# Pre-norm relational graph layer with residual, 64 batches, block products

A Trainium2 kernel in Tile, and a series of changes to it. Each change is traced through the code, then its result is given.

`main_path` goes over the 64 batches twice. The first sweep computes degrees, layer norm and neighbour averages, keeps the left operands and partial sums in DRAM tiles, and adds eight of fifteen block products; the second sweep reloads them through `front2` and `load_sums` and adds the other seven. TensorE multiplies into PSUM, Vector adds the banks into `o` and cuts operands into words, ScalarE copies and scales, and GpSimd forms most left sums in place. In the second sweep four products use operands split into `F32R` words, which take over slots of tags whose earlier tiles have had their last use. Tile derives the semaphores from the accesses and hands a slot on when the earlier tile of its tag has had its last access; `general_path` runs only if `adj` holds values other than 0 and 1.

## The reference

~~~python
import numpy as np
import jax
import jax.numpy as jnp
def _softmax(x, axis=-1):
    return jax.nn.softmax(x, axis=axis)
def _gelu(x):
    return jax.nn.gelu(x, approximate=True)
def _silu(x):
    return jax.nn.silu(x)
def _sigmoid(x):
    return jax.nn.sigmoid(x)
def _layernorm(x, axis=-1, eps=1e-5):
    m = jnp.mean(x, axis=axis, keepdims=True)
    v = jnp.var(x, axis=axis, keepdims=True)
    return (x - m) / jnp.sqrt(v + eps)
def _scatter_add(tgt, idx, src, axis=0):
    return tgt.at[idx].add(src)
def _segment_sum(src, seg, n):
    return jax.ops.segment_sum(src, seg, n)
kernel_name = 'mk_adj_preln_d1_adj_768_5037e4'
def setup_inputs(seed: int = 0):
    np.random.seed(seed)
    _w = jnp.asarray
    def _rec_inputs():
        import jax
        import jax.numpy as jnp
        _gk = jax.random.key(seed)
        x = -0.001003 + 1 * jax.random.normal(jax.random.fold_in(_gk, 1), (64, 256, 768), jnp.float32)
        _a = jax.random.bernoulli(jax.random.fold_in(_gk, 2), 0.015625, (64, 256, 256))
        adj = _a.astype(jnp.int32)
        return x, adj
    x, adj = _rec_inputs()
    def _L0_gnn_setup():
        import jax, jax.numpy as jnp
        import numpy as np
        B, L, H = (8, 256, 768)
        R = 128
        NUM_REL = 80
        NUM_BASE = NUM_REL // 2
        key = jax.random.key(seed)
        ks = jax.random.split(key, 12)
        s = 0.02
        E = jax.random.normal(ks[3], (NUM_REL, R), jnp.float32) * s
        E = E.at[0].set(0.0)
        return {'hidden_states': jax.random.normal(ks[0], (B, L, H), jnp.float32), 'heads': jax.random.randint(ks[1], (B, L, L), 0, 2), 'rels': jax.random.randint(ks[2], (B, L, L), 0, NUM_BASE), 'E': E, 'Wadj': jax.random.normal(ks[4], (H, H), jnp.float32) * s, 'badj': jnp.zeros((H,), jnp.float32), 'Wrev': jax.random.normal(ks[5], (H, H), jnp.float32) * s, 'brev': jnp.zeros((H,), jnp.float32), 'Wself': jax.random.normal(ks[6], (H, H), jnp.float32) * s, 'bself': jnp.zeros((H,), jnp.float32), 'Wr': jax.random.normal(ks[7], (H, R), jnp.float32) * s, 'br': jnp.zeros((H,), jnp.float32), 'Wrr': jax.random.normal(ks[8], (H, R), jnp.float32) * s, 'brr': jnp.zeros((H,), jnp.float32)}
    _L0_gnn_all = _L0_gnn_setup()
    _L0_gnn_in = {k: v for k, v in _L0_gnn_all.items() if k in ('E', 'Wadj', 'badj', 'Wrev', 'brev', 'Wself', 'bself', 'Wr', 'br', 'Wrr', 'brr', )}
    del _L0_gnn_all
    return {
        "x": x,
        "adj": adj,
        "L0_gnn_E": _L0_gnn_in["E"],
        "L0_gnn_Wadj": _L0_gnn_in["Wadj"],
        "L0_gnn_badj": _L0_gnn_in["badj"],
        "L0_gnn_Wrev": _L0_gnn_in["Wrev"],
        "L0_gnn_brev": _L0_gnn_in["brev"],
        "L0_gnn_Wself": _L0_gnn_in["Wself"],
        "L0_gnn_bself": _L0_gnn_in["bself"],
        "L0_gnn_Wr": _L0_gnn_in["Wr"],
        "L0_gnn_br": _L0_gnn_in["br"],
        "L0_gnn_Wrr": _L0_gnn_in["Wrr"],
        "L0_gnn_brr": _L0_gnn_in["brr"],
    }
def reference(x, adj, L0_gnn_E, L0_gnn_Wadj, L0_gnn_badj, L0_gnn_Wrev, L0_gnn_brev, L0_gnn_Wself, L0_gnn_bself, L0_gnn_Wr, L0_gnn_br, L0_gnn_Wrr, L0_gnn_brr):
    import jax
    import jax.numpy as jnp
    def _L0_gnn_ref(hidden_states, heads, rels, E, Wadj, badj, Wrev, brev, Wself, bself, Wr, br, Wrr, brr):
        import jax, jax.numpy as jnp
        import numpy as np
        B, L, H = (8, 256, 768)
        R = 128
        NUM_REL = 80
        NUM_BASE = NUM_REL // 2
        hs = hidden_states
        adj = heads.astype(hs.dtype)
        radj = jnp.swapaxes(adj, 1, 2)
        deg = adj.sum(-1)
        rdeg = radj.sum(-1)
        deg_c = jnp.where(deg > 0, deg, 1.0)
        rdeg_c = jnp.where(rdeg > 0, rdeg, 1.0)
        ctx = jnp.matmul(adj, hs @ Wadj.T + badj) / deg_c[..., None]
        ctx = ctx + jnp.matmul(radj, hs @ Wrev.T + brev) / rdeg_c[..., None]
        ctx = ctx + hs @ Wself.T + bself
        agg = jnp.einsum('bij,bijr->bir', adj, E[rels])
        rel = agg @ Wr.T + br * deg[..., None]
        rr = jnp.swapaxes(rels, 1, 2) + NUM_BASE
        rr = jnp.where(rr > NUM_BASE, rr, 0)
        ragg = jnp.einsum('bij,bijr->bir', radj, E[rr])
        rel = rel + ragg @ Wrr.T + brr * rdeg[..., None]
        return ctx + rel
    h = jnp.maximum(_layernorm(x, axis=-1), 0.0)
    x = x + _L0_gnn_ref(h, adj, adj, L0_gnn_E, L0_gnn_Wadj, L0_gnn_badj, L0_gnn_Wrev, L0_gnn_brev, L0_gnn_Wself, L0_gnn_bself, L0_gnn_Wr, L0_gnn_br, L0_gnn_Wrr, L0_gnn_brr)
    return x
~~~

## The kernel

This version passes the check below.

~~~python
from contextlib import ExitStack
import concourse.bass as bass
import concourse.tile as tile
from concourse import mybir
from concourse.bass import ts
from concourse.masks import make_identity
from concourse._compat import with_exitstack
F32 = mybir.dt.float32
F32R = mybir.dt.float32r
BF16 = mybir.dt.bfloat16
I32 = mybir.dt.int32
AF = mybir.ActivationFunctionType
ALU = mybir.AluOpType
AX = mybir.AxisListType
P = 128
EPS = 1e-5
NMEAN, RSTD, RDEG, RRDEG = 8, 9, 10, 11
FIRST = -4096
STEP = 4096.0
PRODUCTS = {
    5: ("b0+b1", "+10"),
    7: ("a1+a2", "+22"),
    9: ("a0+a2", "+20"),
    15: ("b1+b2", "+11"),
    10: ("b2-a1", "+22 -11"),
    11: ("a1", "-12 +22 +10"),
    2: ("a2+b2", "+21 -01 -22"),
    3: ("a1+b1", "+12 -02 -11"),
    8: ("a1+b0+b1", "+02 -10"),
    6: ("a0+a2+b2", "+01 -20"),
    4: ("b2", "+21 -11 -20"),
    14: ("a0+a1+b0+b1", "-02"),
    12: ("a0+a2+b0+b2", "-01"),
    13: ("a0", "-00 +20 +02"),
    1: ("b0", "-00 +10 +01"),
}
LEFT1 = {
    "b0+b1": ("b0", ALU.add, "b1", "t0"),
    "b2-a1": ("b2", ALU.subtract, "a1", "t1"),
    "a1+b1": ("a1", ALU.add, "b1", "t2"),
    "a1+b0+b1": ("a1+b1", ALU.add, "b0", "b0"),
    "a0+a1+b0+b1": ("a0", ALU.add, "a1+b0+b1", "b1"),
    "a2+b2": ("a2", ALU.add, "b2", "a2"),
}
LEFT2 = {
    "a0+a2": ("a0", ALU.add, "a2", "a0"),
    "a1+a2": ("a1", ALU.add, "a2", "a1"),
    "a0+a2+b2": ("a0+a2", ALU.add, "b2", "a2"),
    "b1+b2": ("b1", ALU.add, "b2", "b1"),
    "a0+a2+b0+b2": ("b0", ALU.add, "a0+a2+b2", "a0+a2"),
}
ROWS = ((0, 1, None), (1, 2, None), (0, None, 2), (0, 2, 0), (1, None, 1), (1, 1, 0))
ORDER1 = (
    (5, "y", None, ((1, 1, 0),)),
    (10, "z", None, ((1, 1, 2),)),
    (8, "y", None, ((1, 1, 2),)),
    (11, "w", None, ((-1, 0, 2),)),
    (14, "y", 2, ((-1, 0, 2),)),
    (3, "w", 1, ((1, 1, 2),)),
    (13, "y", 3, ((-1, 0, 0),)),
    (2, "z", 0, ((1, 0, 1),)),
)
ORDER2 = (
    (7, "v", None, None),
    (9, "x", None, ((1, 0, 0),)),
    (15, "u", None, None),
    (7, "v", None, ((1, 0, 1, 2),)),
    (6, "x", None, ((1, 0, 1),)),
    (15, "u", None, ((1, 1, 1, 2),)),
    (4, "t", None, None),
    (12, "x", 4, ((-1, 1, 1),)),
    (4, "t", None, ((-1, 0, 1), (1, 1, 1))),
    (9, "x", None, None),
    (1, "x", 5, ((-1, 1, 0),)),
)
WORDS = {9: (5, 10), 7: (8, 11), 15: (14, 3), 4: (13, 2)}
LEFT_WORDS = (("x", "t0"), ("a", "a", "t1"), ("adj", "row", "t2"))
@with_exitstack
def kernel_body(
    ctx: ExitStack,
    tc: tile.TileContext,
    x: bass.AP,
    x_t: bass.AP,
    adj: bass.AP,
    e_t: bass.AP,
    wadj_t: bass.AP,
    wrev_t: bass.AP,
    wself_t: bass.AP,
    wr_t: bass.AP,
    wrr_t: bass.AP,
    bias: bass.AP,
    out: bass.AP,
):
    nc = tc.nc
    B, L, H = x.shape
    NREL = e_t.shape[1]
    NBASE = NREL // 2
    C = L // P
    F = H // P
    HO = H // 2
    NB = H // 3
    NROW = 5
    x_v = x.rearrange("b (c p) d -> b p c d", p=P)
    xt_v = x_t.rearrange("b (f p) i -> b p f i", p=P)
    adj_v = adj.rearrange("b (c p) s j -> b p c s j", p=P)
    out_v = out.rearrange("b (c p) d -> b p c d", p=P)
    const = ctx.enter_context(tc.tile_pool(name="const", bufs=1))
    ident = const.tile([P, P], F32, name="ident")
    make_identity(nc, ident)
    ones = const.tile([P, 1], F32, name="ones")
    nc.vector.memset(ones, 1.0)
    half = const.tile([P, C], F32, name="half")
    nc.vector.memset(half, -0.5)
    others = const.tile([P, B], F32, name="others")
    flag = const.tile([1, 1], I32, name="flag")
    def main_path(main: ExitStack):
        pool1 = main.enter_context(tc.tile_pool(name="pool1", bufs=1))
        pool2 = main.enter_context(tc.tile_pool(name="pool2", bufs=2))
        pool3 = main.enter_context(tc.tile_pool(name="pool3", bufs=3))
        dram = main.enter_context(tc.tile_pool(name="dram", bufs=3, space=bass.MemoryType.DRAM))
        kept = main.enter_context(tc.tile_pool(name="kept", bufs=1, space=bass.MemoryType.DRAM))
        ps3 = main.enter_context(tc.tile_pool(name="ps3", bufs=3, space=bass.MemoryType.PSUM))
        ps2 = main.enter_context(tc.tile_pool(name="ps2", bufs=2, space=bass.MemoryType.PSUM))
        ps1 = main.enter_context(tc.tile_pool(name="ps1", bufs=1, space=bass.MemoryType.PSUM))
        W = {n: pool1.tile([P, F, NB], F32, name=f"w{n}") for n in PRODUCTS}
        rows = pool1.tile([P, len(ROWS), NB], F32R, name="rows")
        hilo = pool1.tile([P, 2, C, H], F32R, tag="hilo", name="hilo")
        xT = pool1.tile([P, F, L], F32, tag="xT", name="xT")
        tok = [pool1.tile([P, C, NROW], F32, name=f"tok{i}") for i in range(2)]
        cols = [pool1.tile([P, C, 64], F32, name=f"cols{i}") for i in range(2)]
        def load_weights(products):
            for n in products:
                right = PRODUCTS[n][1]
                k, o = int(right[1]), int(right[2])
                v = (wadj_t, wrev_t, wself_t)[k].rearrange("(f p) o -> p f o", p=P)
                nc.sync.dma_start(W[n], v[:, :, ts(o, NB)])
        single = {right[1:]: n for n, (_, right) in PRODUCTS.items() if len(right) == 3}
        turned = set()
        def turn(n):
            if PRODUCTS[n][1][0] == "-" and n not in turned:
                nc.scalar.activation(W[n], W[n], AF.Copy, scale=-1.0)
                turned.add(n)
        def combine_weights(n, eng):
            first, *others = PRODUCTS[n][1].split()
            if not others:
                turn(n)
            for k, other in enumerate(others):
                m = single[other[1:]]
                turn(m)
                if other[0] == PRODUCTS[m][1][0]:
                    if first[0] == "-" and k == 0:
                        eng.tensor_tensor(W[n], W[m], W[n], op=ALU.subtract)
                    else:
                        eng.tensor_tensor(W[n], W[n], W[m], op=ALU.add)
                else:
                    assert first[0] == "+" or k > 0
                    eng.tensor_tensor(W[n], W[n], W[m], op=ALU.subtract)
        R = {}
        def load_rows():
            sizes = {"full": len(ROWS) * NB, "brow": H, "pick": 2 * P, "eT": NREL}
            work = pool2.tile([P, sum(sizes.values())], F32, tag="X", name="rows_work")
            wr = pool2.tile([P, 2, H], F32, tag="Xs", name="rows_wr")
            at = 0
            for n, size in sizes.items():
                R[n] = work[:, at : at + size]
                at += size
            for k in range(2):
                R[f"wr{k}"] = wr[:, k, :]
            nc.gpsimd.memset(work[:, : at - NREL], 0.0)
            R["full"] = R["full"].rearrange("p (k n) -> p k n", n=NB)
            R["pick"] = R["pick"].rearrange("p (k n) -> p k n", n=P)
            brow = R["brow"]
            nc.sync.dma_start(R["eT"], e_t)
            nc.sync.dma_start(R["wr0"], wr_t)
            nc.sync.dma_start(R["wr1"], wrr_t)
            for q in range(4):
                nc.sync.dma_start(brow[q * 32 : q * 32 + NROW, :], bias)
        def prepare_rows():
            eT, brow, pick = (R[n] for n in ("eT", "brow", "pick"))
            wr = R["wr0"], R["wr1"]
            for k, at in ((0, 1), (1, NBASE + 1)):
                to = pick[:, k, :].rearrange("p (q r) -> p q r", q=4)[:, :, 3 + k]
                nc.scalar.activation(to, eT[:, at : at + 1].to_broadcast([P, 4]), AF.Copy)
            for n in range(2):
                pr = ps2.tile([P, 512], F32, tag="pa", name=f"pr{n}")
                for k in range(2):
                    nc.tensor.matmul(pr[:, :HO], pick[:, k, :], wr[k][:, ts(n, HO)], start=(k == 0), stop=(k == 1))
                nc.vector.tensor_add(brow[:, ts(n, HO)], brow[:, ts(n, HO)], pr[:, :HO])
        def place_rows():
            brow, full = R["brow"], R["full"]
            hi = W[1].bitcast(F32R)
            for c in range(C):
                at = slice(c * 64, (c + 1) * 64)
                for k, (of, plus, minus) in enumerate(ROWS):
                    if of == c and minus is None:
                        nc.scalar.activation(full[at, k, :], brow[at, ts(plus, NB)], AF.Copy)
                    elif of == c and plus is None:
                        nc.scalar.activation(full[at, k, :], brow[at, ts(minus, NB)], AF.Copy, scale=-1.0)
                    elif of == c:
                        nc.gpsimd.tensor_tensor(
                            full[at, k, :], brow[at, ts(plus, NB)], brow[at, ts(minus, NB)], op=ALU.subtract
                        )
            nc.scalar.activation(hi, full, AF.Copy)
            nc.gpsimd.tensor_tensor(rows, full, hi.bitcast(F32), op=ALU.subtract)
            for q in (0, 2):
                at = slice(q * 32, (q + 1) * 32)
                nc.scalar.activation(rows[at], hi[at].bitcast(F32), AF.Copy)
        S = [{} for _ in range(B)]
        def load_x(b):
            s = S[b]
            s["x"] = pool1.tile([P, C, H], F32, tag="x", name=f"x_{b}")
            nc.sync.dma_start(s["x"], x_v[b])
        def load_adj(b):
            s = S[b]
            s["adj"] = pool1.tile([P, C, 2, L], I32, tag="adj", name=f"adj_{b}")
            nc.sync.dma_start(s["adj"], adj_v[b])
        def load_xt(b):
            s = S[b]
            nc.sync.dma_start(xT, xt_v[b])
        def load_sums(b, sweep):
            s = S[b]
            s["o"] = pool2.tile([P, C, H], F32, tag="o", name=f"o{sweep}_{b}")
            nc.sync.dma_start(s["o"], x_v[b] if sweep == 1 else s["sums"])
        def store_sums(b, c, sweep):
            s = S[b]
            if sweep == 1 and "sums" not in s:
                s["sums"] = kept.tile([P, C, H], F32, name=f"sums_{b}")
            to = s["sums"] if sweep == 1 else out_v[b]
            nc.sync.dma_start(to[:, c, :], s["o"][:, c, :])
        def degrees(b):
            s = S[b]
            t = tok[b % 2]
            s["a"] = pool2.tile([P, C, 2, L], F32R, tag="a", name=f"a_{b}")
            s["squares"] = pool2.tile([P, C], F32, tag="squares", name=f"squares_{b}")
            for c in range(C):
                for k in range(2):
                    nc.scalar.activation(s["a"][:, c, k, :], s["adj"][:, c, k, :], AF.Copy, accum_out=t[:, c, 4 - k : 5 - k])
                junk = pool1.tile([P, L], BF16, tag="junk", name=f"junk_{b}_{c}")
                nc.scalar.activation(junk, s["adj"][:, c, 1, :], AF.Square, accum_out=s["squares"][:, c : c + 1])
        def statistics(b):
            s = S[b]
            t, v = tok[b % 2], cols[b % 2]
            stats = pool2.tile([P, C, 2, 6], F32, tag="stats", name=f"stats_{b}")
            for c in range(C):
                for n in range(2):
                    nc.vector.bn_stats(stats[:, c, n, :], s["x"][:, c, ts(n, HO)])
                nc.vector.bn_aggr(v[:, c, NMEAN : RSTD + 1], stats[:, c, :, :])
            nc.vector.tensor_scalar(v[:, :, RSTD], v[:, :, RSTD], EPS, None, op0=ALU.add)
            nc.gpsimd.tensor_tensor(v[:, :, RSTD], v[:, :, RSTD], half, op=ALU.pow)
            nc.vector.tensor_scalar(v[:, :, NMEAN], v[:, :, NMEAN], -1.0, None, op0=ALU.mult)
            rest = pool2.tile([P, C], F32, tag="rest", name=f"rest_{b}")
            nc.vector.scalar_tensor_tensor(
                rest, s["squares"], 1.0, t[:, :, 3], op0=ALU.mult, op1=ALU.subtract, accum_out=others[:, b : b + 1]
            )
            nc.vector.tensor_scalar(t[:, :, 0:2], t[:, :, 3:5], 0.0, None, op0=ALU.is_gt)
            nc.vector.tensor_scalar(v[:, :, RDEG : RRDEG + 1], t[:, :, 3:5], 1.0, None, op0=ALU.max)
            nc.vector.reciprocal(v[:, :, RDEG : RRDEG + 1], v[:, :, RDEG : RRDEG + 1])
            to = v.rearrange("p c (k r) -> p c k r", k=2)[:, :, :, :NROW]
            nc.vector.tensor_copy(to, t.unsqueeze(2).to_broadcast([P, C, 2, NROW]))
        def spread(b):
            s = S[b]
            v = cols[b % 2]
            pt = ps1.tile([P, P], F32, tag="pt", name=f"pt_{b}")
            nc.tensor.transpose(pt, v.rearrange("p c k -> p (c k)"), ident)
            line = pool2.tile([P, P], F32, tag="line", name=f"line_{b}")
            nc.scalar.activation(line, pt, AF.Copy)
            s["tokT"] = pool3.tile([P, P], F32R, tag="tokT", name=f"tokT_{b}")
            nc.scalar.activation(s["tokT"], line, AF.Copy)
            d = dram.tile([4, C, P], F32, tag="d", name=f"d_{b}")
            for c in range(C):
                nc.sync.dma_start(d[:, c, :], line[c * 64 + NMEAN : c * 64 + RRDEG + 1, :])
            s["row"] = pool1.tile([P, 4, L], F32, tag="row", name=f"row_{b}")
            nc.sync.dma_start(
                s["row"].rearrange("p k i -> p (k i)"), d.rearrange("k c p -> (k c p)").partition_broadcast(P)
            )
            s["line"] = kept.tile([P, P], F32, name=f"kept_line_{b}")
            nc.sync.dma_start(s["line"], line)
        def normalise(b, c, last):
            s = S[b]
            v = cols[b % 2]
            rstd = v[:, c, RSTD : RSTD + 1]
            hx, hi, lo = (v[:, c, :] for v in (s["x"], hilo[:, 0], hilo[:, 1]))
            if last:
                nc.vector.scalar_tensor_tensor(lo, hx, rstd, hi.bitcast(F32), op0=ALU.mult, op1=ALU.subtract)
            else:
                nc.scalar.activation(hx, hx, AF.Relu, bias=v[:, c, NMEAN : NMEAN + 1])
                nc.scalar.activation(hi, hx, AF.Copy, scale=rstd)
        def new_left(b, sweep):
            s = S[b]
            third = sweep == 2 and b % 3 == 0 and b > 0
            s["X"] = (pool1 if third else pool2).tile(
                [P, F, 2, L], F32, tag="hilo" if third else "X", name=f"X{sweep}_{b}"
            )
            s["Xs"] = (pool1 if third else pool2).tile([P, F, L], F32, tag="xT" if third else "Xs", name=f"Xs{sweep}_{b}")
            s["L"] = {f"{'ab'[c]}{k}": s["X"][:, :, k, ts(c, P)] for c in range(C) for k in range(2)}
            s["L"] |= {f"{'ab'[c]}2": s["Xs"][:, :, ts(c, P)] for c in range(C)}
        def store_left(b):
            s = S[b]
            for n, many in (("X", 2), ("Xs", 1)):
                s["kept_" + n] = kept.tile([P, F, many, L], F32, name=f"kept_{n}_{b}")
                nc.scalar.dma_start(s["kept_" + n], s[n] if many > 1 else s[n].unsqueeze(2))
        def self_features(b):
            s = S[b]
            row = s["row"]
            parts = ((nc.gpsimd, 0, F),) if b > 0 else ((nc.gpsimd, 0, F // 2), (nc.vector, F // 2, F))
            for eng, f0, f1 in parts:
                for k, op in ((0, ALU.add), (1, ALU.mult)):
                    v = xT[:, f0:f1, :]
                    eng.tensor_tensor(v, v, row[:, k : k + 1, :].to_broadcast([P, f1 - f0, L]), op=op)
            nc.scalar.activation(s["Xs"], xT, AF.Relu)
        def aggregate(b, f):
            s = S[b]
            pa = ps2.tile([P, 512], F32, tag="pa", name=f"pa_{b}_{f}")
            k = 0
            for c in range(C):
                for part in range(2):
                    nc.tensor.matmul(
                        pa, hilo[:, part, c, ts(f, P)], s["a"][:, c, :, :].rearrange("p s i -> p (s i)"),
                        start=(k == 0), stop=(k == 2 * C - 1),
                    )
                    k += 1
            nc.vector.tensor_mul(
                s["X"][:, f, :, :].rearrange("p s i -> p (s i)"), pa, s["row"][:, 2:4, :].rearrange("p s i -> p (s i)")
            )
        def combine_left(b, name, eng=None):
            L = S[b]["L"]
            x, op, y, home = {**LEFT1, **LEFT2}[name]
            if home in L:
                L[name] = L[home]
            else:
                L[name] = pool1.tile([P, F, P], F32, tag=home, name=f"{name}_{b}")
            (eng or nc.gpsimd).tensor_tensor(L[name], L[x], L[y], op=op)
        left_words, right_words = {}, {}
        def split_left(b, n):
            value = S[b]["L"][PRODUCTS[n][0]]
            words = []
            for tag in LEFT_WORDS[len(left_words) % 3]:
                many = 2 if tag == "x" else 1
                pool = pool2 if tag == "a" else pool1
                t = pool.tile([P, many, F, P], F32R, tag=tag, name=f"words{len(words)}_{n}_{b}")
                words += [t[:, k] for k in range(many)]
            top = pool2.tile([P, F, P], F32, tag="top", name=f"top{n}_{b}")
            nc.vector.tensor_scalar(top.bitcast(I32), value.bitcast(I32), FIRST, None, op0=ALU.bitwise_and)
            nc.scalar.activation(words[0], top, AF.Copy)
            nc.vector.tensor_tensor(words[1], value, top, op=ALU.subtract)
            nc.vector.scalar_tensor_tensor(words[2], words[1].bitcast(F32), -STEP, top, op0=ALU.mult, op1=ALU.add)
            left_words[b, n] = words
        def split_right(n, k):
            work = pool1.tile([P, 2, F, NB], F32, tag="hilo", name=f"work{n}_{k}")
            top, rest = work[:, 0], work[:, 1]
            names = [(f"w{m}", f"w{n}_{i}") for i, m in enumerate((*WORDS[n], n))]
            tiles = [pool1.tile([P, F, NB], F32R, tag=t, name=m) for t, m in (names[:2] if k == 0 else names[2:])]
            right_words.setdefault(n, []).extend(tiles)
            if k == 0:
                nc.vector.tensor_scalar(top.bitcast(I32), W[n].bitcast(I32), FIRST, None, op0=ALU.bitwise_and)
                nc.scalar.activation(tiles[0], top, AF.Copy)
            nc.vector.tensor_tensor(rest, W[n], top if k == 0 else right_words[n][0].bitcast(F32), op=ALU.subtract)
            if k == 0:
                nc.vector.scalar_tensor_tensor(tiles[1], top, -1.0 / STEP, rest, op0=ALU.mult, op1=ALU.add)
            else:
                nc.scalar.activation(tiles[0], rest, AF.Copy, scale=STEP)
        def product_first(b, n, ps):
            l, r = left_words[b, n], right_words[n]
            for k in range(2):
                for f in range(F):
                    nc.tensor.matmul(
                        ps, l[k][:, f, :], r[2 * k][:, f, :], start=(k == 0 and f == 0), stop=(k == 1 and f == F - 1)
                    )
            nc.scalar.activation(ps, ps, AF.Copy, scale=1.0 + 1.0 / STEP)
        def product(b, n, ps, start, row=None):
            words = (b, n) in left_words
            if words:
                l, r, start = left_words[b, n][2], right_words[n][1], False
            else:
                l, r = S[b]["L"][PRODUCTS[n][0]], W[n]
            for f in range(F):
                nc.tensor.matmul(
                    ps, l[:, f, :], r[:, f, :], start=(start and f == 0), stop=(row is None and f == F - 1),
                    skip_group_check=not start,
                )
            if row is not None:
                nc.tensor.matmul(ps, S[b]["tokT"], rows[:, row, :], start=False, stop=True, skip_group_check=not start)
        def add_out(b, ps, sign, c, n, many=1):
            o = S[b]["o"][:, c, n * NB : (n + many) * NB]
            if many > 1:
                o = o.rearrange("p (k n) -> p k n", k=many)
                ps = ps.unsqueeze(1).to_broadcast([P, many, NB])
            if sign > 0:
                nc.vector.tensor_add(o, o, ps)
            else:
                nc.vector.tensor_sub(o, o, ps)
        def multiply(b, n, bank, row, reads, sweep):
            banks = S[b].setdefault(f"banks{sweep}", {})
            if reads is None and (b, n) not in left_words:
                return
            start = bank not in banks
            if start:
                pool, tag = (ps1, "xy"[b % 2] if bank == "x" else bank) if bank in ("x", "y") else (ps3, "q")
                banks[bank] = pool.tile([P, 512], F32, tag=tag, name=f"{bank}{sweep}_{b}")[:, :NB]
            if reads is None:
                product_first(b, n, banks[bank])
                return
            product(b, n, banks[bank], start, row)
            for read in reads:
                add_out(b, banks[bank], *read)
        def flag_others():
            total = pool1.tile([P, 1], F32, name="total")
            nc.vector.tensor_reduce(total, others, AX.X, ALU.add)
            pf = ps1.tile([P, P], F32, tag="pt", name="pf")
            nc.tensor.matmul(pf[:1, :1], total, ones[:, :1], start=True, stop=True)
            nc.vector.tensor_scalar(flag, pf[:1, :1], 1.0, None, op0=ALU.min)
        def start():
            load_x(0)
            load_adj(0)
            load_xt(0)
            load_weights((5,))
            degrees(0)
            statistics(0)
            spread(0)
            load_rows()
            load_weights((10, 15, 8))
            load_adj(1)
            load_sums(0, 1)
            for c in range(C):
                normalise(0, c, False)
                normalise(0, c, True)
            load_x(1)
            load_weights((7, 11, 14, 3, 13, 9, 2, 12))
            new_left(0, 1)
            self_features(0)
            for f in range(F):
                aggregate(0, f)
            prepare_rows()
            load_xt(1)
            store_left(0)
            degrees(1)
            load_adj(2)
            combine_left(0, "b0+b1")
            combine_left(0, "b2-a1", nc.vector)
            combine_left(0, "a1+b1")
            combine_left(0, "a1+b0+b1")
            combine_weights(10, nc.vector)
        def first_step(k):
            if k == 0:
                turn(14)
            if k < len(ORDER1) - 2 and ORDER1[k + 2][0] != 14:
                combine_weights(ORDER1[k + 2][0], nc.vector)
            if k == 1:
                statistics(1)
            if k == 2:
                place_rows()
                spread(1)
            if k == 3:
                for c in range(C):
                    normalise(1, c, False)
                    normalise(1, c, True)
                load_x(2)
        def others_of_step(M, A, N, k):
            if A is not None:
                if k == 0:
                    new_left(A, 1)
                    self_features(A)
                for f in ((0, 1), (2, 3), (4,), (5,))[k] if 0 <= k < 4 else ():
                    aggregate(A, f)
                if k == 3:
                    store_left(A)
            if N is not None:
                if k == 0:
                    degrees(N)
                if k == 1:
                    statistics(N)
                    load_xt(N)
                if k == 2 and N + 1 < B:
                    load_adj(N + 1)
                if k == 3:
                    spread(N)
                if k == 4:
                    for c in range(C):
                        normalise(N, c, False)
                if k in (5, 6):
                    normalise(N, k - 5, True)
                if k == 6 and N + 1 < B:
                    load_x(N + 1)
        def step1(t):
            M, A, N = t, t + 1, t + 2
            A, N = (b if b < B else None for b in (A, N))
            wait = {0: 4, 1: 2}.get(t, 0)
            if A is not None:
                load_sums(A, 1)
            for k, product_of in enumerate(ORDER1):
                if t == 0:
                    first_step(k)
                if k == 2:
                    combine_left(M, "a0+a1+b0+b1")
                if k == 3:
                    combine_left(M, "a2+b2")
                multiply(M, *product_of, 1)
                for at in range(k, k + 1 if k + 1 < len(ORDER1) else k + 1 + wait):
                    others_of_step(M, A, N, at - wait)
                if t == B - 1 and k == 2:
                    flag_others()
                    load_sums(0, 2)
                    front2(0)
                if k == 5:
                    store_sums(M, 1, 1)
            if t == 1:
                for n in (12, 6, 4, 1):
                    combine_weights(n, nc.vector)
            if A is not None:
                for name in ("b0+b1", "b2-a1", "a1+b1", "a1+b0+b1"):
                    combine_left(A, name)
            store_sums(M, 0, 1)
        def front2(b):
            s = S[b]
            new_left(b, 2)
            nc.scalar.dma_start(s["X"], s["kept_X"])
            nc.scalar.dma_start(s["Xs"], s["kept_Xs"][:, :, 0, :])
            line = pool2.tile([P, P], F32, tag="line", name=f"line2_{b}")
            nc.sync.dma_start(line, s["line"])
            s["line2"] = line
        def step2(t):
            M, A = t, t + 1
            s = S[M]
            if A < B:
                load_sums(A, 2)
            if M > 1 and M + 2 < B:
                front2(M + 2)
            if M == 0:
                front2(1)
            s["tokT"] = pool3.tile([P, P], F32R, tag="tokT", name=f"tokT2_{M}")
            nc.scalar.activation(s["tokT"], s["line2"], AF.Copy)
            for k, (n, *how) in enumerate(ORDER2):
                b = A if (n, how[-1]) == (9, None) else M
                if k == (2 if M < 2 else 0):
                    combine_left(M, "a0+a2+b0+b2")
                if k == (3 if M == 0 else 0) and A < B:
                    ahead2(A)
                if b < B:
                    multiply(b, n, *how, 2)
                if M < 2 and n in WORDS and how[-1] is not None:
                    split_right(n, M)
                if k == 1 and M > 1:
                    split_left(M, 4)
                if 1 < A < B and k in (3, 5, 8):
                    split_left(A, {3: 9, 5: 7, 8: 15}[k])
                if how[-1] and n == 4:
                    store_sums(M, 0, 2)
            store_sums(M, 1, 2)
            if M < 2 and M + 2 < B:
                front2(M + 2)
        def ahead2(b):
            for name in ("a0+a2", "a1+a2", "a0+a2+b2", "b1+b2"):
                combine_left(b, name)
        nc.scalar.activation(half[:, :1], half[:, :1], AF.Copy)
        for i in range(2):
            nc.vector.memset(tok[i], 1.0)
            nc.vector.memset(cols[i], 0.0)
        start()
        for t in range(B):
            step1(t)
            if t == 0:
                load_weights((6, 4, 1))
        ahead2(0)
        for t in range(B):
            step2(t)
    def general_path(sub: ExitStack):
        pool1 = sub.enter_context(tc.tile_pool(name="g1", bufs=1))
        psum = sub.enter_context(tc.tile_pool(name="gp", bufs=2, space=bass.MemoryType.PSUM))
        w_sb = [pool1.tile([P, F, H], F32, name=f"g_w{i}") for i in range(3)]
        for t, src in zip(w_sb, (wadj_t, wrev_t, wself_t)):
            nc.sync.dma_start(t, src.rearrange("(f p) o -> p f o", p=P))
        brow = pool1.tile([NROW, H], F32, name="g_brow")
        nc.sync.dma_start(brow, bias)
        eT = pool1.tile([P, NREL], F32, name="g_eT")
        nc.sync.dma_start(eT, e_t)
        wide = pool1.tile([P, P], F32, name="g_ones")
        nc.vector.memset(wide, 1.0)
        ew = pool1.tile([NREL, 2, H], F32, name="g_ew")
        for s, src in enumerate((wr_t, wrr_t)):
            w = pool1.tile([P, H], F32, name=f"g_wr{s}")
            nc.sync.dma_start(w, src)
            for n in range(2):
                pe = psum.tile([P, 512], F32, tag="po", name=f"g_pe{s}{n}")
                nc.tensor.matmul(pe[:NREL, :HO], eT, w[:, ts(n, HO)], start=True, stop=True)
                nc.vector.tensor_copy(ew[:, s, ts(n, HO)], pe[:NREL, :HO])
        with tc.For_i(0, B, 1) as b:
            x_sb = pool1.tile([P, C, H], F32, name="g_x")
            nc.sync.dma_start(x_sb, x_v[b])
            adj_sb = pool1.tile([P, C, 2, L], I32, name="g_adj")
            nc.sync.dma_start(adj_sb, adj_v[b])
            val = pool1.tile([P, C, 2, L], F32, name="g_val")
            nc.vector.tensor_copy(val, adj_sb)
            stats = pool1.tile([P, C, 2, 6], F32, name="g_stats")
            mv = pool1.tile([P, C, 2], F32, name="g_mv")
            h = pool1.tile([P, C, H], F32, name="g_h")
            for c in range(C):
                for n in range(2):
                    nc.vector.bn_stats(stats[:, c, n, :], x_sb[:, c, ts(n, HO)])
                nc.vector.bn_aggr(mv[:, c, :], stats[:, c, :, :])
            nc.vector.tensor_scalar(mv[:, :, 1], mv[:, :, 1], EPS, None, op0=ALU.add)
            nc.gpsimd.tensor_tensor(mv[:, :, 1], mv[:, :, 1], half, op=ALU.pow)
            for c in range(C):
                nc.vector.tensor_scalar(
                    h[:, c, :], x_sb[:, c, :], mv[:, c, 0:1], 0.0, op0=ALU.subtract, op1=ALU.max
                )
                nc.vector.tensor_scalar(h[:, c, :], h[:, c, :], mv[:, c, 1:2], None, op0=ALU.mult)
            tok = pool1.tile([P, C, NROW], F32, name="g_tok")
            nc.vector.memset(tok, 1.0)
            for k in range(2):
                nc.vector.tensor_reduce(tok[:, :, 4 - k], val[:, :, k, :], AX.X, ALU.add)
            nc.vector.tensor_scalar(tok[:, :, 0:2], tok[:, :, 3:5], 0.0, None, op0=ALU.is_gt)
            nc.vector.scalar_tensor_tensor(
                tok[:, :, 0:2], tok[:, :, 3:5], 0.0, tok[:, :, 0:2], op0=ALU.min, op1=ALU.add
            )
            tokT = pool1.tile([NROW, L], F32, name="g_tokT")
            for c in range(C):
                pt = psum.tile([P, 512], F32, tag="pt", name=f"g_pt{c}")
                nc.tensor.transpose(pt[:NROW, :P], tok[:, c, :], ident)
                nc.vector.tensor_copy(tokT[:, ts(c, P)], pt[:NROW, :P])
            pd = psum.tile([P, 512], F32, tag="pt", name="g_pd")
            for c in range(C):
                nc.tensor.matmul(
                    pd, wide, val[:, c].rearrange("p s i -> p (s i)"), start=(c == 0), stop=(c == C - 1)
                )
            rdeg = pool1.tile([P, 2 * L], F32, name="g_rdeg")
            nc.vector.tensor_scalar(rdeg, pd, 0.0, None, op0=ALU.is_le)
            nc.vector.scalar_tensor_tensor(rdeg, pd, 0.0, rdeg, op0=ALU.max, op1=ALU.add)
            nc.vector.reciprocal(rdeg, rdeg)
            left = pool1.tile([P, F, 3, L], F32, name="g_left")
            for f in range(F):
                pa = psum.tile([P, 512], F32, tag="pt", name=f"g_pa{f}")
                for c in range(C):
                    nc.tensor.matmul(
                        pa, h[:, c, ts(f, P)], val[:, c].rearrange("p s i -> p (s i)"),
                        start=(c == 0), stop=(c == C - 1),
                    )
                nc.vector.tensor_mul(left[:, f, 0:2, :].rearrange("p s i -> p (s i)"), pa, rdeg)
                ph = psum.tile([P, 512], F32, tag="po", name=f"g_ph{f}")
                for c in range(C):
                    nc.tensor.transpose(ph[:, ts(c, P)], h[:, c, ts(f, P)], ident)
                nc.vector.tensor_copy(left[:, f, 2, :], ph[:, :L])
            junk = pool1.tile([P, L], F32, name="g_junk")
            idx = pool1.tile([P, C, 2, L], F32, name="g_idx")
            for c in range(C):
                fwd, ifwd = val[:, c, 1, :], idx[:, c, 1, :]
                rev, irev = val[:, c, 0, :], idx[:, c, 0, :]
                nc.vector.tensor_scalar(ifwd, fwd, 0.0, float(NREL), op0=ALU.is_lt, op1=ALU.mult)
                nc.vector.tensor_add(ifwd, ifwd, fwd)
                nc.vector.tensor_scalar(ifwd, ifwd, 0.0, float(NREL - 1), op0=ALU.max, op1=ALU.min)
                nc.vector.tensor_scalar(irev, rev, float(NBASE), float(NREL - 1), op0=ALU.add, op1=ALU.min)
                nc.vector.scalar_tensor_tensor(irev, rev, 0.0, irev, op0=ALU.is_gt, op1=ALU.mult)
            sums = pool1.tile([P, NREL], F32, name="g_sums")
            sumsT = pool1.tile([NREL, 2, L], F32, name="g_sumsT")
            for s in range(2):
                for c in range(C):
                    for k in range(NREL):
                        nc.vector.scalar_tensor_tensor(
                            junk, idx[:, c, 1 - s, :], float(k), val[:, c, 1 - s, :], op0=ALU.is_equal, op1=ALU.mult,
                            accum_out=sums[:, k : k + 1],
                        )
                    ps = psum.tile([P, 512], F32, tag="pt", name=f"g_ps{s}{c}")
                    nc.tensor.transpose(ps[:NREL, :P], sums, ident)
                    nc.vector.tensor_copy(sumsT[:, s, ts(c, P)], ps[:NREL, :P])
            for c in range(C):
                for n in range(2):
                    terms = [(tokT[:, ts(c, P)], brow)]
                    terms += [(sumsT[:, s, ts(c, P)], ew[:, s, :]) for s in range(2)]
                    terms += [(left[:, f, s, ts(c, P)], w_sb[s][:, f, :]) for f in range(F) for s in range(3)]
                    po = psum.tile([P, 512], F32, tag="po", name=f"g_po{c}{n}")
                    for k, (lhsT, w) in enumerate(terms):
                        nc.tensor.matmul(
                            po[:, :HO], lhsT, w[:, ts(n, HO)], start=(k == 0), stop=(k == len(terms) - 1)
                        )
                    o = x_sb[:, c, ts(n, HO)]
                    nc.vector.tensor_add(o, po[:, :HO], o)
            nc.sync.dma_start(out_v[b], x_sb)
    with ExitStack() as main:
        with tc.manual_schedule():
            main_path(main)
    any_other = nc.values_load(flag[0:1, 0:1])
    with tc.If(any_other > 0), ExitStack() as sub:
        general_path(sub)
_PRE = "L0_gnn_"
_TRANSPOSED = ("E", "Wadj", "Wrev", "Wself", "Wr", "Wrr")
_ROWS = ("badj", "brev", "bself", "br", "brr")
def kernel(**inputs):
    import numpy as _np
    import concourse.bacc as _bacc
    import concourse.tile as _tile
    from concourse import mybir as _mybir
    from concourse.bass_utils import run_bass_kernel_spmd as _run
    x, adj = _np.asarray(inputs["x"]), _np.asarray(inputs["adj"])
    given = {
        "x": x,
        "x_t": x.transpose(0, 2, 1),
        "adj": _np.stack([adj.transpose(0, 2, 1), adj], axis=2),
        **{n: _np.asarray(inputs[_PRE + n]).T for n in _TRANSPOSED},
        "bias": _np.stack([_np.asarray(inputs[_PRE + n]) for n in _ROWS]),
    }
    nc = _bacc.Bacc("TRN2", target_bir_lowering=False, num_devices=1)
    arrays, args = {}, []
    for name, a in given.items():
        a = _np.ascontiguousarray(a)
        arrays[f"in_{name}_dram"] = a
        args.append(nc.dram_tensor(f"in_{name}_dram", a.shape, _mybir.dt.from_np(a.dtype), kind="ExternalInput").ap())
    args.append(nc.dram_tensor("out_0_dram", x.shape, _mybir.dt.float32, kind="ExternalOutput").ap())
    with _tile.TileContext(nc) as tc:
        kernel_body(tc, *args)
    r = _run(nc, [arrays], core_ids=[0])
    return r.results[0]["out_0_dram"]
~~~

## The check

Each version is built for the chip and then run in the instruction-level simulator with its race detector on. The run must end, and the outputs must be finite and agree with the reference within bounds. A version can fail by a data race (a PSUM bank conflict among them), a semaphore race, a deadlock, NaN or inf, wrong values, a read of memory that it has not written, or a refusal by the build. The simulator fills memory that was never written with NaN and refuses most reads of bytes that still belong to an earlier tile. Tile gives a tile its slot at its first write; tiles of one tag take their slots in the order in which the code first writes them, while other ready work may be reordered; a deadlock over slots is found when the kernel is built.

## Change 1, to the kernel above

~~~diff
--- before.py
+++ after.py
@@ -216,7 +216,8 @@
             nc.sync.dma_start(s["adj"], adj_v[b])
         def load_xt(b):
             s = S[b]
-            nc.sync.dma_start(xT, xt_v[b])
+            s["xT"] = pool1.tile([P, F, L], F32, tag="xT", name=f"xT_{b}")
+            nc.sync.dma_start(s["xT"], xt_v[b])
         def load_sums(b, sweep):
             s = S[b]
             s["o"] = pool2.tile([P, C, H], F32, tag="o", name=f"o{sweep}_{b}")
@@ -279,7 +280,10 @@
             s = S[b]
             v = cols[b % 2]
             rstd = v[:, c, RSTD : RSTD + 1]
-            hx, hi, lo = (v[:, c, :] for v in (s["x"], hilo[:, 0], hilo[:, 1]))
+            if c == 0 and not last:
+                s["hi"] = pool1.tile([P, C, H], F32R, tag="hl0", name=f"hi_{b}")
+                s["lo"] = pool1.tile([P, C, H], F32R, tag="hl1", name=f"lo_{b}")
+            hx, hi, lo = (s[n][:, c, :] for n in ("x", "hi", "lo"))
             if last:
                 nc.vector.scalar_tensor_tensor(lo, hx, rstd, hi.bitcast(F32), op0=ALU.mult, op1=ALU.subtract)
             else:
~~~

The change makes `load_xt` write a per-batch tile of tag `xT`, and makes `normalise` write per-batch `hi` and `lo` tiles of the new tags `hl0` and `hl1`. Two things are to be checked: whether `aggregate` and `self_features` read the tiles that `normalise` and `load_xt` now write, and whether `pool1` holds `hl0` and `hl1` beside the tiles it already has.

`aggregate` passes `hilo[:, part, c, ts(f, P)]` to the matmuls, and `self_features` reads `xT[:, f0:f1, :]`. Both names are the tiles made at the top of `main_path`. After the diff `normalise` writes `s["hi"]` and `s["lo"]` and `load_xt` writes `s["xT"]`, so nothing fills the two old tiles before they are read. That fault would fail the check by itself.

Space is settled inside `kernel_body`, before anything runs. Per partition `pool1` holds fifteen `w{n}` of 6 KiB (90), `rows` 6, `hilo` 12, `xT` 6, `x` 6, `adj` 4, `row` 4, `t0` to `t2` 9 and 1.7 of small tiles: 138.7 KiB. `hilo` stays, and `hl0` and `hl1` add 6 each, making 150.7.

With 0.8 for `const`, some 56.5 KiB remain of the 208 that the Trainium skill's SBUF page gives as usable. `pool2` comes next and doubles `X` 12, `Xs` 6, `o` 6, `a` 4, `top` 3 and `line` 0.5: 63 KiB. It does not fit, and the build stops there.

Verdict: the build refuses it.

Result: the version was refused by the build.

~~~text
ValueError: Not enough space for pool "pool2" with 63.3125 kb per partition, max_allocated=0 in MemoryType.SB. There was 56.34375 kb per partition left
  Pool allocated at kernel.py:118
  line 712, in kernel: kernel_body(tc, *args)
~~~

## Change 2, to the kernel above

~~~diff
--- before.py
+++ after.py
@@ -345,32 +345,31 @@
             nc.vector.tensor_tensor(words[1], value, top, op=ALU.subtract)
             nc.vector.scalar_tensor_tensor(words[2], words[1].bitcast(F32), -STEP, top, op0=ALU.mult, op1=ALU.add)
             left_words[b, n] = words
-        def split_right(n, k):
-            work = pool1.tile([P, 2, F, NB], F32, tag="hilo", name=f"work{n}_{k}")
+        def split_right(n):
+            work = pool1.tile([P, 2, F, NB], F32, tag="hilo", name=f"work{n}")
             top, rest = work[:, 0], work[:, 1]
-            names = [(f"w{m}", f"w{n}_{i}") for i, m in enumerate((*WORDS[n], n))]
-            tiles = [pool1.tile([P, F, NB], F32R, tag=t, name=m) for t, m in (names[:2] if k == 0 else names[2:])]
-            right_words.setdefault(n, []).extend(tiles)
-            if k == 0:
-                nc.vector.tensor_scalar(top.bitcast(I32), W[n].bitcast(I32), FIRST, None, op0=ALU.bitwise_and)
-                nc.scalar.activation(tiles[0], top, AF.Copy)
-            nc.vector.tensor_tensor(rest, W[n], top if k == 0 else right_words[n][0].bitcast(F32), op=ALU.subtract)
-            if k == 0:
-                nc.vector.scalar_tensor_tensor(tiles[1], top, -1.0 / STEP, rest, op0=ALU.mult, op1=ALU.add)
-            else:
-                nc.scalar.activation(tiles[0], rest, AF.Copy, scale=STEP)
+            nc.vector.tensor_scalar(top.bitcast(I32), W[n].bitcast(I32), FIRST, None, op0=ALU.bitwise_and)
+            nc.gpsimd.tensor_tensor(rest, W[n], top, op=ALU.subtract)
+            first, others, diff = (
+                pool1.tile([P, F, NB], F32R, tag=f"w{m}", name=f"w{n}_{k}")
+                for k, m in enumerate((WORDS[n][0], n, WORDS[n][1]))
+            )
+            nc.scalar.activation(first, top, AF.Copy)
+            nc.scalar.activation(others, rest, AF.Copy, scale=STEP)
+            nc.vector.scalar_tensor_tensor(diff, top, -1.0 / STEP, rest, op0=ALU.mult, op1=ALU.add)
+            right_words[n] = first, others, diff
         def product_first(b, n, ps):
             l, r = left_words[b, n], right_words[n]
             for k in range(2):
                 for f in range(F):
                     nc.tensor.matmul(
-                        ps, l[k][:, f, :], r[2 * k][:, f, :], start=(k == 0 and f == 0), stop=(k == 1 and f == F - 1)
+                        ps, l[k][:, f, :], r[k][:, f, :], start=(k == 0 and f == 0), stop=(k == 1 and f == F - 1)
                     )
             nc.scalar.activation(ps, ps, AF.Copy, scale=1.0 + 1.0 / STEP)
         def product(b, n, ps, start, row=None):
             words = (b, n) in left_words
             if words:
-                l, r, start = left_words[b, n][2], right_words[n][1], False
+                l, r, start = left_words[b, n][2], right_words[n][2], False
             else:
                 l, r = S[b]["L"][PRODUCTS[n][0]], W[n]
             for f in range(F):
@@ -523,7 +522,7 @@
             s = S[M]
             if A < B:
                 load_sums(A, 2)
-            if M > 1 and M + 2 < B:
+            if M > 0 and M + 2 < B:
                 front2(M + 2)
             if M == 0:
                 front2(1)
@@ -537,17 +536,17 @@
                     ahead2(A)
                 if b < B:
                     multiply(b, n, *how, 2)
-                if M < 2 and n in WORDS and how[-1] is not None:
-                    split_right(n, M)
-                if k == 1 and M > 1:
+                if M == 0 and n in WORDS and how[-1] is not None:
+                    split_right(n)
+                if k == 1 and M > 0:
                     split_left(M, 4)
-                if 1 < A < B and k in (3, 5, 8):
+                if A < B and k in (3, 5, 8):
                     split_left(A, {3: 9, 5: 7, 8: 15}[k])
                 if how[-1] and n == 4:
                     store_sums(M, 0, 2)
             store_sums(M, 1, 2)
-            if M < 2 and M + 2 < B:
-                front2(M + 2)
+            if M == 0 and B > 2:
+                front2(2)
         def ahead2(b):
             for name in ("a0+a2", "a1+a2", "a0+a2+b2", "b1+b2"):
                 combine_left(b, name)
~~~

The change makes `split_right` build all three right words during batch 0, and lets batch 1 use split words, with `front2(3)` issued earlier. Two things are to be checked: whether every read of `W[n]` precedes the word that takes its slot of tag `w{n}`, and whether `product_first` and `product` index the reordered `right_words` so that each left word meets its partner.

For each `n` in `WORDS`, batch 0 runs `product(0, n)` at k = 1, 3, 5 or 8, and `split_right(n)` follows. Vector masks `W[n]`, GpSimd subtracts `top` from it, and only then does ScalarE write `others`, tag `w{n}`, from `rest`. Batch 1 gets left words for 9, 7 and 15 at k = 3, 5 and 8 of batch 0 and for 4 at k = 1 of its own step, each before that product's first multiply. No later line reads `W[n]`. The four `work` tiles precede `X2_3` in `hilo`, and `line2_3` waits on the sync queue for a ScalarE copy of `line2_1`, which needs nothing that stands behind that load there.

Let S be `STEP`. The left words are t, r, t − S·r; the right ones, in order, T, S·R, R − T/S. `product_first` leaves (1 + 1/S)(tT + S·rR). `product`, with index 2, adds tR − tT/S − S·rR + rT. The sum is (t + r)(T + R). ScalarE's rescaling leaves the `has_written` bits set (the Trainium skill's PSUM page), so the second pass accumulates.

Verdict: it passes the check.

Result: the version passed the check.

## Change 3, on top of change 2

~~~diff
--- before.py
+++ after.py
@@ -345,11 +345,11 @@
             nc.vector.tensor_tensor(words[1], value, top, op=ALU.subtract)
             nc.vector.scalar_tensor_tensor(words[2], words[1].bitcast(F32), -STEP, top, op0=ALU.mult, op1=ALU.add)
             left_words[b, n] = words
-        def split_right(n):
+        def split_right(n, eng):
             work = pool1.tile([P, 2, F, NB], F32, tag="hilo", name=f"work{n}")
             top, rest = work[:, 0], work[:, 1]
             nc.vector.tensor_scalar(top.bitcast(I32), W[n].bitcast(I32), FIRST, None, op0=ALU.bitwise_and)
-            nc.gpsimd.tensor_tensor(rest, W[n], top, op=ALU.subtract)
+            eng.tensor_tensor(rest, W[n], top, op=ALU.subtract)
             first, others, diff = (
                 pool1.tile([P, F, NB], F32R, tag=f"w{m}", name=f"w{n}_{k}")
                 for k, m in enumerate((WORDS[n][0], n, WORDS[n][1]))
@@ -530,17 +530,17 @@
             nc.scalar.activation(s["tokT"], s["line2"], AF.Copy)
             for k, (n, *how) in enumerate(ORDER2):
                 b = A if (n, how[-1]) == (9, None) else M
-                if k == (2 if M < 2 else 0):
+                if k == (2 if M == 0 else 0):
                     combine_left(M, "a0+a2+b0+b2")
-                if k == (3 if M == 0 else 0) and A < B:
+                if k == (5 if M == 0 else 0) and A < B:
                     ahead2(A)
                 if b < B:
                     multiply(b, n, *how, 2)
                 if M == 0 and n in WORDS and how[-1] is not None:
-                    split_right(n)
-                if k == 1 and M > 0:
+                    split_right(n, nc.gpsimd if k < 5 else nc.vector)
+                if k == 1 and M > 1:
                     split_left(M, 4)
-                if A < B and k in (3, 5, 8):
+                if 1 < A < B and k in (3, 5, 8):
                     split_left(A, {3: 9, 5: 7, 8: 15}[k])
                 if how[-1] and n == 4:
                     store_sums(M, 0, 2)
~~~

The change chooses the subtracting engine in `split_right` by step, moves `combine_left` and `ahead2` calls, and stops splitting the left operands of batch 1. Two things are to be checked: whether the `W[n]` that `product` reads for batch 1 still holds its slot after `split_right`, and whether `a0+a2` of batch 1 keeps its value until product 9 reads it.

`split_left` now needs `1 < A` or `M > 1`, so `(1, 9)` is not in `left_words` and `product(1, 9)` at k = 1 of batch 1 reads `W[9]`. That tile keeps the one slot of `w9` until then. At k = 1 of batch 0 `split_right` already writes `others`, tag `w9`, so this ScalarE write waits. It reads `rest`, so `work9` keeps the one slot of `hilo`, and at k = 3 the mask into `work7` waits on Vector.

`main_path` is under `tc.manual_schedule()`, which, by its name, leaves each engine in code order, and the Trainium skill's PSUM page calls the GpSimd queue strict FIFO. At k = 3 GpSimd's subtraction for 7 waits for that mask. `ahead2(1)`, now at k = 5, stands behind it. It makes the `a0+a2` that `product(1, 9)` needs, and that product alone frees `w9`. The circle is closed.

At the second place, batch 1 combines `a0+a2+b0+b2` at k = 0 into the bytes of `a0+a2`, before product 9 reads them. Those wrong values need a run; the deadlock is met in the build.

Verdict: it deadlocks.

Result: the version deadlocked.

~~~text
DeadlockException: Deadlock detected!
Tile w9_1_11231 (needed by I-11234, InstActivation from kernel.py::358) is waiting for a slot of tag 'w9' of pool 'pool1' (bufs=1); all of that tag's slots are held by w9_95.
Tile work7_11245 (needed by I-11246, InstTensorScalarPtr from kernel.py::351) is waiting for a slot of tag 'hilo' of pool 'pool1' (bufs=1); all of that tag's slots are held by work9_11227.
If the tiles on a line above must be live at the same time, raise bufs= for their tag or give some of them another tag.
  line 706, in kernel: with _tile.TileContext(nc) as tc:
~~~

## Change 4, on top of change 2

~~~diff
--- before.py
+++ after.py
@@ -530,9 +530,9 @@
             nc.scalar.activation(s["tokT"], s["line2"], AF.Copy)
             for k, (n, *how) in enumerate(ORDER2):
                 b = A if (n, how[-1]) == (9, None) else M
-                if k == (2 if M < 2 else 0):
+                if k == (2 if M == 0 else 0):
                     combine_left(M, "a0+a2+b0+b2")
-                if k == (3 if M == 0 else 0) and A < B:
+                if k == 0 and A < B:
                     ahead2(A)
                 if b < B:
                     multiply(b, n, *how, 2)
~~~

The change issues `ahead2(1)` at the first step of batch 0 and the `a0+a2+b0+b2` combination of batch 1 at its first step. Two things are to be checked: whether every reader of `a0+a2` for batch 1 comes before the combination that overwrites it, and whether `ahead2(1)` can run there on the tiles `front2(1)` loads without a circular wait.

`a0+a2` of batch 1 lives in the bytes of `a0` in `X2_1`. It is read by `combine_left` for `a0+a2+b2` inside `ahead2(1)`, and by the mask and the subtraction of `split_left(1, 9)` at k = 3 of batch 0. `product_first(1, 9)` at k = 9 and `product(1, 9)` in the next step read the words instead. The combination `a0+a2+b0+b2` writes those bytes at k = 0 of batch 1, after all three reads in the code, and Tile orders a write behind earlier reads. Its inputs `b0` and `a0+a2+b2` have been ready since batch 0.

`front2(1)` stands before the loop of `step2(0)`. `X2_1` and `Xs2_1` take the slots of `X1_63` and `Xs1_63`, whose last readers are in `step1(63)`; `X2_0` and `Xs2_0` keep the other two. The four sums of `ahead2(1)` have homes `a0`, `a1`, `a2` and `b1`, all inside loaded tiles, so they ask for no slot. Apart from its own earlier sums, GpSimd waits there for two loads that depend on first-sweep work, so no circle forms.

Verdict: it passes the check.

Result: the version passed the check.

## Change 5, on top of change 4

~~~diff
--- before.py
+++ after.py
@@ -545,8 +545,8 @@
                 if how[-1] and n == 4:
                     store_sums(M, 0, 2)
             store_sums(M, 1, 2)
-            if M == 0 and B > 2:
-                front2(2)
+            if M < 2 and M + 2 < B:
+                front2(M + 2)
         def ahead2(b):
             for name in ("a0+a2", "a1+a2", "a0+a2+b2", "b1+b2"):
                 combine_left(b, name)
~~~

The change calls `front2(M + 2)` at the end of `step2` for the first two batches, so `front2(3)` is issued at both ends of batch 1. Two things are to be checked: whether the second `X2_3` and `Xs2_3` can obtain the single slots of `hilo` and `xT`, and whether the additional `line2_3` finds a slot of tag `line` without a circular wait.

Tag `hilo` has one slot, and the code writes it in the order `work9`, `work7`, `work15`, `work4` in batch 0, then `X2_3` at the start and again at the end of batch 1. The first `X2_3` has one access, the load from `kept_X`. Between the two calls the steps use `S[1]` and `S[2]` only, because `A` is 2. The tile is therefore released when its load is done, and the second `X2_3` follows. `Xs2_3` does the same in `xT`. `new_left` replaces `S[3]["L"]`, and `ahead2(3)` first reads it in `step2(2)`, so batch 3 sees the second load of the same kept data.

Tag `line` has two slots. The first `line2_3` takes that of `line2_1`, which the ScalarE copy into `tokT2_1` frees; the load waits on the sync queue, and that copy needs nothing behind it there. The other slot holds `line2_2` until `step2(2)`. The first `line2_3` has no reader, so its slot is free after its load and the second one takes it. No wait leads back to itself.

Verdict: it passes the check.

Result: the version passed the check.

## Change 6, to the kernel above

~~~diff
--- before.py
+++ after.py
@@ -523,7 +523,7 @@
             s = S[M]
             if A < B:
                 load_sums(A, 2)
-            if M > 1 and M + 2 < B:
+            if M > 0 and M + 2 < B:
                 front2(M + 2)
             if M == 0:
                 front2(1)
~~~

The change issues `front2(M + 2)` at the start of `step2` for batch 1 as well, while the call at its end stays. Two things are to be checked: whether the two `X2_3` tiles and the `work` tiles of `split_right(n, 1)` can take the one `hilo` slot in turn, and whether batch 3 reads only tiles that the later `front2(3)` has filled.

In code order tag `hilo` is written by `work4_0` at the end of batch 0, by `X2_3` from the new call, by `work9_1`, `work7_1`, `work15_1` and `work4_1` at k = 1, 3, 5 and 8 of batch 1, and by `X2_3` from the call at the end. The first `X2_3` is accessed only by its load on the ScalarE queue, so its slot is free when that load completes. Each `work` tile is read only inside its own `split_right`. Every holder thus ends on accesses that stand before the first write of the next, and none waits for a later one.

`new_left` and `front2` replace `S[3]["X"]`, `["Xs"]`, `["L"]` and `["line2"]`. Apart from the two `front2(3)` calls, batch 1 reads only `S[1]` and `S[2]`; `ahead2(3)` in `step2(2)` is the first reader of `X`, `Xs` and `L`, and the ScalarE copy into `tokT2_3` in `step2(3)` is that of `line2`; both get the second tiles, filled from `kept_X`, `kept_Xs` and the kept line. `Xs2_3` follows itself in `xT`. The first `line2_3` waits on the sync queue for the ScalarE copy of `line2_1`, which needs nothing behind it there, and the second takes its slot after its load, as nothing reads it.

Verdict: it passes the check.

Result: the version passed the check.
